# A change to a kernel

A Trainium2 kernel in raw Bass. Each change is traced through the code before it is run; then its result is given, and at the end why.

## The inputs

From the reference program:

~~~python
kernel_name = 'mk_adj_resnorm_d4_adj_r2_0cf339'
~~~

The reference program's inputs, by name, type and shape:

~~~text
x: float32 [32, 256, 128]
adj: float32 [256, 256]
L0_gnn_W1: float32 [256, 128]
L0_gnn_b1: float32 [256]
L0_gnn_g1: float32 [256]
L0_gnn_be1: float32 [256]
L0_gnn_W2: float32 [128, 256]
L0_gnn_b2: float32 [128]
L0_gnn_g2: float32 [128]
L0_gnn_be2: float32 [128]
L1_gnn_W_lin: float32 [128, 128]
L1_gnn_W_val: float32 [128, 128]
L1_gnn_a: float32 [4, 32]
L1_gnn_W_out: float32 [128, 128]
L1_gnn_src: int32 [256]
L1_gnn_dst: int32 [256]
L2_gnn_W1: float32 [128, 256]
L2_gnn_W2: float32 [256, 512]
L2_gnn_W3: float32 [512, 128]
L3_gnn_W: float32 [128, 128]
L3_gnn_a: float32 [256, 1]
~~~

## The kernel

This version passes the check below. Parts that the changes do not touch are left out, as marked.

~~~python
from contextlib import ExitStack
import concourse.bass as bass
from concourse import mybir
F32 = mybir.dt.float32
F32R = mybir.dt.float32r
I32 = mybir.dt.int32
ALU = mybir.AluOpType
ACT = mybir.ActivationFunctionType
AX_X = mybir.AxisListType.X
P = 128
B, N, D = 32, 256, 128
T = N // P
E = 256
ET = E // P
# ... lines 15 to 18 left out
GA, GB = H2A // P, H2B // P
Q = B // 2
IT = Q // 2
W = 2 * N
# ... lines 23 to 27 left out
def build(nc, x, adj, adj_t, w1_t, w2_t, bn_cols, wv_t, wq_t, a_head, wo_t, src,
          dst, edge_cols, l2w1, l2w2, l2w3, l3w, l3a, l3w_t, out):
    ctx = ExitStack()
    with ctx:
        def sb(name, shape, dt=F32, scope=ctx):
            return scope.enter_context(nc.sbuf_tensor(name, shape, dt))
        def sem(name):
            return ctx.enter_context(nc.semaphore(name))
        def hilo(name, shape, scope=ctx):
            return sb(name + "_hi", shape, F32R, scope), sb(name + "_lo", shape, F32R, scope)
        psum = ctx.enter_context(nc.psum_tensor("psum", [P, 8, 512], F32))
        def bank(k, n=1):
            return psum[:, k:k + n, :]
        def gathered_bank(s):
            return bank(2 + 2 * s, 2)
        def in_turn(*makers):
            made = []
            for k, make in enumerate(makers):
                scope = ctx if k == len(makers) - 1 else ExitStack()
                made.append(make(scope))
                if scope is not ctx:
                    scope.close()
            return made
# ... lines 51 to 86 left out
        xn = keep_x[:].rearrange("p q (t j d) -> p q t j d", t=T, j=2)
        oraw = keep_x
        s_adj, s_small, s_edge, s_wts = sem("in_adj"), sem("in_small"), sem("in_edge"), sem("in_weights")
        pz = sem("constants")
        dc, pc = sem("setup_chain_vector"), sem("setup_chain_pool")
# ... lines 92 to 102 left out
        ob = sb("ob", [P, 2, T, 2, D], scope=scope_o)
# ... lines 104 to 113 left out
        def wait_apart(eng, own, signal, value):
            if not isinstance(value, int):
                value = eng.snap(value)
            eng.wait_ge(own, 1)
            eng.wait_ge(signal, value)
# ... lines 119 to 121 left out
        class LayerNorm:
            def __init__(self, tag):
                names = ("added", "stats", "mean", "var", "rstd", "done")
                self.added, self.stats, self.mean, self.var, self.rstd, self.done = (sem(f"ln{tag}_{k}") for k in names)
                self.st = sb(f"ln{tag}_st", [P, 2, 4, 6])
# ... lines 127 to 133 stand in the diff
                for k in range(4):
                    i = dve.bn_stats(ln.st[:, s, k, :], y(s, k // 2, k % 2))
            i.then_inc(ln.stats, 2)
            wait_apart(dve, dc, ln.stats, 2 * p + 2)
            for s in range(2):
                for k in range(4):
                    i = dve.bn_aggr(ln.ag[:, s, k, :], ln.st[:, s, k, :])
# ... lines 141 to 152 stand in the diff
                           ACT.Sqrt, bias=eps[:]).then_inc(ln.var, 1)
        def ln_rstd(dve, p, ln):
            dve.wait_ge(ln.var, p + 1)
            dve.reciprocal(ln.r[:], ln.v[:]).then_inc(ln.rstd, 1)
        def ln_apply(dve, y, dst_of, p, s, ln):
            dve.wait_ge(ln.rstd, p + 1)
# ... lines 159 to 164 stand in the diff
            pe.matmul(o, lhs[0], rhs[1], start=False, stop=False)
            return pe.matmul(o, lhs[1], rhs[0], start=False, stop=stop)
        bnt_ready, t1_done = sem("bnt_ready"), sem("t1_done")
        x1_hi, x1_lo = sem("x1_hi"), sem("x1_lo")
        g_done, g_out, e_done = sem("g_done"), sem("g_out"), sem("e_done")
        z_done, z_ready, l_ready = sem("z_done"), sem("z_ready"), sem("l_ready")
        ve_done, ve_out = sem("ve_done"), sem("ve_out")
        x_in2 = [sem("x_again0"), sem("x_again1")]
        sm = sem("softmax_chain")
        sm_exp, sm_t1, sm_t2 = sem("softmax_exp"), sem("scores_turned"), sem("attn_turned")
        wv_ready, wv_hi_ok, wv_lo_ok, y1_done, y1_out, o1_done = sem("wv_ready"), sem("wv_hi_ok"), sem("wv_lo_ok"), sem("y1_done"), sem("y1_out"), sem("o1_done")
# ... lines 176 to 179 left out
        h2_done, h2_out = sem("h2_done"), sem("h2_out")
        s3_done, s3_hi, s3_lo = sem("s3_done"), sem("s3_hi"), sem("s3_lo")
        o2_done = sem("o2_done")
        x3_ready, t3_done, xt3_out = sem("x3_ready"), sem("t3_done"), sem("xt3_out")
        s2_done, s1_out, tm_done, m_step = sem("s2_done"), sem("s1_out"), sem("tm_done"), sem("m_step")
        zt_ready, lk_ready, ex_ready = sem("zt_ready"), sem("lk_ready"), sem("ex_ready")
        exr_done, ext_hi_ok, ext_lo_ok = sem("ex_turned"), sem("ext_hi_ok"), sem("ext_lo_ok")
# ... lines 187 to 192 stand in the diff
                               lambda c: hilo("pt", [P, 2, W], c), lambda c: hilo("s3", [P, 2, T, 2, D], c))
        x3_lo, l1 = in_turn(lambda c: sb("x3_lo", [P, 2, T, 2, D], F32R, c), lambda c: sb("l1", [P, 2, W], scope=c))
        setup1 = ExitStack()
        edge_i = sb("edge_i", [P, 2, E], I32, scope=setup1)
# ... lines 197 to 211 left out
        x1s = hilo("x1s", [P, 2, T, 2, D])
        z1 = sb("z1", [P, 2, W])
# ... lines 214 to 218 left out
        prod = sb("prod", [P, T, E], scope=setup2)
        diff = sb("diff", [P, 2, E], scope=setup2)
        sq = sb("sq", [P, T, N], scope=setup2)
        adj_dst = sb("adj_dst", [P, T, E], scope=setup2)
        setup2.close()
        xs = hilo("xs", [P, 2, T, 2, D])
        wv = sb("wv", [P, 2, ET, 2, D])
        sc, x3 = in_turn(lambda c: sb("sc", [P, 4, E], scope=c), lambda c: sb("x3", [P, 2, T, 2, D], scope=c))
        ecol_i = sb("ecol_i", [P, 2, ET], I32)
        ecol_f = sb("ecol_f", [P, 2, ET])
        key_col = sb("key_col", [P, ET])
        rank = sb("rank", [P, ET])
        sorted_col = sb("sorted_col", [P, ET])
        dinv = sb("dinv", [P, T])
        root = sb("root", [P, T])
        soft = sb("soft", [P, 2, 4, N])
        m3 = sb("m3", [P, 2, 4])
        s1c = sb("s1c", [P, 2, 4])
        zm = sb("zm", [P, 3, 2, 4])
        rs = sb("rs", [P, 2, 4])
        ri = sb("ri", [P, 2, 4])
        scope0 = ExitStack()
        hraw = sb("hraw", [P, H0 // P, Q, W], scope=scope0)
        scope0.close()
        vall = sb("vall", [P, ET, B, D])
# ... lines 244 to 249 left out
        HALF = P // 2
        SM_STEPS, SM_EXP, SM_RESULT = 10, 5, 9
        block = ctx.enter_context(nc.Block())
        @block.sync
        def _(sp):
            sp.dma_start(adj_sb, adj.rearrange("(t p) m -> p t m", p=P)).then_inc(s_adj, 16)
            sp.dma_start(adjt_sb, adj_t.rearrange("(t p) m -> p t m", p=P)).then_inc(s_adj, 16)
            def load_x(s, q, to):
                sp.dma_start(xin[:, s, 0, :, :], x_nat[:, 0, bass.ds(2 * q, 2), :]).then_inc(to[s], 16)
                sp.dma_start(xin[:, s, 1, :, :], x_nat[:, 1, bass.ds(2 * q, 2), :]).then_inc(to[s], 16)
# ... lines 260 to 272 left out
            sp.wait_ge(x0_lo, Q)
            load_x(0, 0, x_in2)
            load_x(1, 1, x_in2)
            with sp.Fori(1, IT) as p:
                for s in range(2):
                    sp.wait_ge(ln0.added, 2 * p + s - 1)
                    load_x(s, 2 * p + s, x_in2)
            with sp.Fori(0, IT) as p:
                for s in range(2):
                    sp.wait_ge(ln3.done, 2 * p + s + 1)
                    for t in range(T):
                        sp.dma_start(out_nat[:, t, bass.ds(4 * p + 2 * s, 2), :], ob[:, s, t, :, :]).then_inc(stored[s], 16)
# ... lines 285 to 287 left out
        def _(pool):
# ... lines 289 to 343 left out
            pool.tensor_tensor(wgt[1][:], sq[:], wgt[0][:], ALU.subtract).then_inc(wgt_ready, 1)
# ... lines 345 to 353 left out
            pool.tensor_tensor(diff[:, 0, 1:E], sorted_bc[:, 0, 1:E], sorted_bc[:, 0, 0:E - 1], ALU.subtract)
            link(pool.tensor_tensor(diff[:, 1, 0:E - 1], sorted_bc[:, 0, 1:E], sorted_bc[:, 0, 0:E - 1], ALU.subtract))
            link(pool.tensor_scalar(same[:], diff[:], 0.0, None, ALU.is_equal))
            pool.tensor_scalar(reset[:], same[:], 1.0, BIG, ALU.subtract, ALU.mult)
# ... lines 358 to 379 stand in the diff
                v = vall[:, :, bass.ds(2 * q, 2), :].rearrange("p t j (h c) -> p t (j h) c", c=DH)
                w = wv[:, s].rearrange("p t j (h c) -> p t (j h) c", c=DH)
                for t in range(ET):
                    a = attn_t[:, t, bass.ds(2 * HEADS * q, 2 * HEADS)].unsqueeze(2).broadcast_to([P, 2 * HEADS, DH])
                    i = pool.tensor_tensor(w[:, t], v[:, t], a, ALU.mult)
                i.then_inc(wv_ready, 1)
            def split_x(p, s, first):
                q = 2 * p + s
                pool.wait_ge(ln1.done, q + 1)
                if not first:
                    pool.wait_ge(pt_done, q - 1)
                pool.tensor_copy(xs[0][:, s], xn[:, q]).then_inc(xs_hi, 1)
                wait_apart(pool, pz, xs_hi, q + 1)
                pool.tensor_tensor(xs[1][:, s], xn[:, q], xs[0][:, s], ALU.subtract).then_inc(xs_lo, 1)
            def take_x3(p, first):
                for s in range(2):
                    q = 2 * p + s
                    pool.wait_ge(ln2.done, q + 1)
                    if not first:
                        pool.wait_ge(t3_done, q - 1)
                    pool.tensor_copy(x3[:, s], xn[:, q]).then_inc(x3_ready, 1)
            def split_x3(p, first):
                for s in range(2):
                    q = 2 * p + s
                    if not first:
                        wait_apart(pool, pz, ax_done, q - 1)
                    pool.tensor_copy(x3_hi[:, s], xn[:, q]).then_inc(x3_hi_ok, 1)
                    wait_apart(pool, pz, x3_hi_ok, q + 1)
                    pool.tensor_tensor(x3_lo[:, s], xn[:, q], x3_hi[:, s], ALU.subtract).then_inc(x3_lo_ok, 1)
            def step(p, two_ahead=True, ahead=True, behind=True, two_behind=True):
                if two_ahead:
                    for s in range(2):
                        weigh(s, 2 * (p + 2) + s, False)
                if behind:
                    ln_power(pool, p - 1, ln2)
                if ahead:
                    ln_power(pool, p + 1, ln1)
                if behind:
                    take_x3(p - 1, not two_behind)
                if ahead:
                    split_x(p + 1, 0, False)
                if two_behind:
                    ln_power(pool, p - 2, ln3)
                if ahead:
                    split_x(p + 1, 1, False)
                if behind:
                    split_x3(p - 1, not two_behind)
# ... lines 427 to 449 left out
        def _(dve):
# ... lines 451 to 495 left out
            def h_stats(p):
                for s in range(2):
                    q = 2 * p + s
                    wait_apart(dve, dc, h_out, q + 1)
# ... lines 500 to 505 left out
            dve.tensor_reduce(rank[:], less[:], AX_X, ALU.add).then_inc(ranks_ready, 1)
# ... lines 507 to 514 left out
            dve.wait_ge(h_stat, Q)
# ... lines 516 to 520 left out
            def coefficients(ks, stats, bias, gamma, beta, turn):
                mean, rstd, scale, shift = (bco[:, c, ks] for c in range(4))
# ... lines 523 to 535 left out
            with dve.Fori(0, IT) as p:
                for s in range(2):
                    q = 2 * p + s
                    dve.wait_ge(o_done, q + 1)
                    dve.tensor_copy(oraw[:, q, :], bank(s)[:, 0, :]).then_inc(o_out, 1)
                    wait_apart(dve, dc, o_out, q + 1)
                    dve.bn_stats(bst2[:, q, :], oraw[:, q, :]).then_inc(o_stat, 1)
# ... lines 543 to 550 stand in the diff
                ln_stats(dve, row(p), p, ln)
                ln_var_eps(dve, p, ln)
            def apply(p, ln):
                for s in range(2):
                    ln_apply(dve, row(p), lambda t, j: row(p)(s, t, j), p, s, ln)
            def sum0(p):
                for s in range(2):
                    q = 2 * p + s
                    dve.wait_ge(t1_done, q + 1)
                    dve.wait_ge(x_in2[s], 32 * (p + 1))
                    dve.tensor_tensor(xn[:, q], bank(s)[:, 0, :].rearrange("p (t j d) -> p t j d", t=T, j=2),
                                      xin[:, s], ALU.add).then_inc(ln0.added, 1)
            def leaky(p):
                for s in range(2):
# ... lines 565 to 572 stand in the diff
                ins.then_inc(sm, 1)
                dve.wait_ge(sm, ss[0])
            score, fwd, top, expo = (sc[0:HALF, k, :] for k in range(4))
            rev = slice(None, None, -1)
            def take_scores(half):
                dve.wait_ge(e_done, (half + 1) * Q // 2)
                sm_link(dve.tensor_copy(esb[:, half], bank(7)[:, 0, 0:2 * P].rearrange(
                    "p (t c) -> p t c", t=ET)[:, :, half * HALF:(half + 1) * HALF]))
            def maxima(half):
                dve.wait_ge(sm_t1, half + 1)
                dve.wait_ge(log_ready, 1)
                sm_link(dve.tensor_tensor(score, bank(6)[0:HALF, 0, 0:E], log_a[0:HALF], ALU.add))
                sm_link(dve.tensor_tensor_scan(fwd, reset[0:HALF, 0, :], score, -BIG, ALU.add, ALU.max))
                sm_link(dve.tensor_tensor_scan(top[:, rev], reset[0:HALF, 1, rev], fwd[:, rev], -BIG, ALU.add, ALU.max))
                sm_link(dve.tensor_tensor(score, score, top, ALU.subtract))
            def normalize(half):
                dve.wait_ge(sm_exp, half + 1)
                sm_link(dve.tensor_tensor_scan(fwd, same[0:HALF, 0, :], expo, 0.0, ALU.mult, ALU.add))
                sm_link(dve.tensor_tensor_scan(top[:, rev], reset[0:HALF, 1, rev], fwd[:, rev], -BIG, ALU.add, ALU.max))
                sm_link(dve.reciprocal(fwd, top))
                sm_link(dve.tensor_tensor(score, expo, fwd, ALU.mult))
            def take_attention(half):
# ... lines 595 to 621 stand in the diff
                dve.tensor_tensor(wv_lo[:, s], wv[:, s], wv_hi[:, s], ALU.subtract).then_inc(wv_lo_ok, 1)
            def both_low(p):
                for s in range(2):
                    weighted_low(p, s)
            both_low(0)
            leaky(IT - 1)
            def add(p, s, done, psum_bank, ln):
                q = 2 * p + s
                dve.wait_ge(done, q + 1)
                dve.tensor_tensor(xn[:, q], bank(psum_bank)[:, 0, :].rearrange("p (t j d) -> p t j d", t=T, j=2), xn[:, q],
                                  ALU.add).then_inc(ln.added, 1)
            def pt_low(p, s):
                dve.wait_ge(pt_hi, 2 * p + s + 1)
                dve.tensor_tensor(pt[1][:, s, :], bank(4 + s)[:, 0, :], pt[0][:, s, :], ALU.subtract).then_inc(pt_lo, 1)
            def h1_low(p, s):
                dve.wait_ge(h1_hi, 2 * p + s + 1)
                dve.scalar_tensor_tensor(out=h1[1][:, s].rearrange("p j t f -> p (j t f)"),
                                         in0=bank(2 * s, 2).rearrange("p k c -> p (k c)"), scalar=0.0,
                                         in1=h1[0][:, s].rearrange("p j t f -> p (j t f)"),
                                         op0=ALU.max, op1=ALU.subtract).then_inc(h1_lo, 1)
            def qt_low(p, s):
                dve.wait_ge(qt_hi, 2 * p + s + 1)
                dve.tensor_tensor(qt[1][:, s], bank(2 * s, 2), qt[0][:, s], ALU.subtract).then_inc(qt_lo, 1)
            def s3_low(p, s):
                dve.wait_ge(s3_hi, 2 * p + s + 1)
                dve.tensor_tensor(s3[1][:, s], bank(s)[:, 0, :].rearrange("p (t j d) -> p t j d", t=T, j=2),
                                  s3[0][:, s], ALU.subtract).then_inc(s3_lo, 1)
            def scores3(p):
# ... lines 650 to 660 left out
                dve.tensor_tensor(zm[:, 0], m3[:], s1c[:], ALU.add).then_inc(m_step, 1)
                dve.wait_ge(m_step, 3 * p + 1)
                dve.scalar_tensor_tensor(out=zm[:, 1], in0=zm[:, 0], scalar=SLOPE, in1=zm[:, 0],
                                         op0=ALU.mult, op1=ALU.max).then_inc(m_step, 1)
                dve.wait_ge(m_step, 3 * p + 2)
                dve.tensor_scalar(zm[:, 2], zm[:, 1], -1.0, None, ALU.mult).then_inc(m_step, 1)
            def leaky3(p):
                for s in range(2):
                    dve.wait_ge(zt_ready, 2 * p + s + 1)
                    z = soft[:, s].rearrange("p k n -> p (k n)")
                    dve.scalar_tensor_tensor(out=z, in0=z, scalar=SLOPE, in1=z, op0=ALU.mult, op1=ALU.max).then_inc(lk_ready, 1)
            def turned_low(p, slots=(0, 1)):
                for s in slots:
                    dve.wait_ge(ext_hi_ok, 2 * p + s + 1)
                    dve.tensor_tensor(ext_lo[:, s].rearrange("p j t n -> p (j t n)"),
                                      bank(2 * s, 2).rearrange("p k c -> p (k c)"),
                                      ext_hi[:, s].rearrange("p j t n -> p (j t n)"), ALU.subtract).then_inc(ext_lo_ok, 1)
            def weights3(p, first):
                if not first:
                    dve.wait_ge(ln3.added, 2 * p)
                dve.wait_ge(ex_ready, 2 * p + 2)
                dve.reciprocal(ri[:], rs[:]).then_inc(r_step, 1)
            def sum3(p, first):
                dve.wait_ge(r_step, p + 1)
                for s in range(2):
# ... lines 686 to 689 left out
                    for t in range(T):
                        for j in range(2):
                            k = 2 * t + j
                            i = dve.scalar_tensor_tensor(
# ... lines 694 to 712 stand in the diff
                if behind:
                    variance(p - 1, ln2, not two_behind)
                if two_behind:
# ... lines 716 to 723 left out
                if two_behind:
                    sum3(p - 2, layer2_first(p))
                    ln_stats(dve, last_sum, p - 2, ln3)
                    ln_var_eps(dve, p - 2, ln3)
# ... lines 728 to 733 stand in the diff
                    leaky3(p - 1)
                for s in range(2):
                    add(p, s, o2_done, 2 + s, ln2)
            def norm3(p):
                for s in range(2):
# ... lines 739 to 754 stand in the diff
            step(IT - 2, two_ahead=False)
            step(IT - 1, two_ahead=False, ahead=False)
            variance(IT - 1, ln2, False)
# ... lines 758 to 774 left out
        def _(act):
            def x0_high(p):
                for s in range(2):
                    act.wait_ge(x_in[s], 32 * (p + 1))
                    act.activation(x0[0][:, s], xin[:, s], ACT.Copy).then_inc(x0_hi, 1)
            def agg_high(p):
                for s in range(2):
                    act.wait_ge(agg_done, 2 * p + s + 1)
                    act.activation(aggt[0][:, s, :], bank(s)[:, 0, :], ACT.Copy).then_inc(agg_hi, 1)
            def h_raw(p):
                for s in range(2):
                    q = 2 * p + s
                    act.wait_ge(h_done, q + 1)
                    act.activation(hraw[:, :, q, :], bank(2 + 2 * s, 2), ACT.Copy).then_inc(h_out, 1)
            act.wait_ge(deg_done, 1)
            act.activation(root_bc[:], bank(0)[:, 0, 0:N], ACT.Sqrt)
            act.activation(root[:], bank(1)[:, 0, 0:T], ACT.Sqrt).then_inc(deg_root, 1)
# ... lines 792 to 801 left out
            act.activation(sorted_col[:], bank(7)[:, 0, 0:ET], ACT.Copy).then_inc(sorted_out, 1)
            def bn_sqrt(ks, turn):
                act.wait_ge(bn_var, turn)
                act.activation(bco[:, 1, ks], bagg[:, ks, 1], ACT.Sqrt, bias=eps[:]).then_inc(bn_root, 1)
# ... lines 806 to 812 left out
            act.activation(adj_dst[:], bank(6)[:, 0, :].rearrange("p (t e) -> p t e", t=T), ACT.Copy).then_inc(adj_dst_out, 1)
            bn_sqrt(slice(2, 3), 2)
            act.wait_ge(bn2_ready, 1)
            def bn_out(p, first):
                for s in range(2):
                    q = 2 * p + s
                    if not first:
                        act.wait_ge(t1_done, q - 1)
                    act.activation(bnt[:, s, :], oraw[:, q, :], ACT.Identity, bias=bco[:, 3, 2:3], scale=bco[:, 2, 2:3]).then_inc(bnt_ready, 1)
            def gathered(p):
# ... lines 823 to 836 stand in the diff
            act.wait_ge(a_edge_done, 1)
            act.activation(log_a[:], bank(6)[:, 0, 0:E], ACT.Ln, bias=log_eps[:]).then_inc(log_ready, 1)
            def softmax_exp(half):
                act.wait_ge(sm, half * SM_STEPS + SM_EXP)
                act.activation(sc[0:HALF, 3, :], sc[0:HALF, 0, :], ACT.Exp).then_inc(sm_exp, 1)
            def weighted_high(p, s, first):
                act.wait_ge(wv_ready, 2 * p + s + 1)
                if not first:
                    act.wait_ge(y1_done, 2 * p + s - 1)
                act.activation(wv_hi[:, s], wv[:, s], ACT.Copy).then_inc(wv_hi_ok, 1)
# ... lines 847 to 869 stand in the diff
            def h1_high(p, s):
                act.wait_ge(h1_done, 2 * p + s + 1)
                act.activation(h1[0][:, s].rearrange("p j t f -> p (j t f)"), bank(2 * s, 2).rearrange("p k c -> p (k c)"),
                               ACT.Relu).then_inc(h1_hi, 1)
            def qt_high(p, s):
                act.wait_ge(qt_done, 2 * p + s + 1)
                act.activation(qt[0][:, s], bank(2 * s, 2), ACT.Copy).then_inc(qt_hi, 1)
            def h2_relu(p, s, g):
                act.wait_ge(h2_done, GB * (2 * p + s) + g + 1)
                act.activation(h2[:, s, g, :], bank(4 + g)[:, 0, :], ACT.Relu).then_inc(h2_out, 1)
            def s3_high(p, s):
                act.wait_ge(s3_done, 2 * p + s + 1)
                act.activation(s3[0][:, s], bank(s)[:, 0, :].rearrange("p (t j d) -> p t j d", t=T, j=2),
                               ACT.Copy).then_inc(s3_hi, 1)
            def turned3(p):
                for s in range(2):
                    act.wait_ge(t3_done, 2 * p + s + 1)
                    act.activation(xt3[:, s, :], bank(4 + s)[:, 0, :], ACT.Copy).then_inc(xt3_out, 1)
# ... lines 888 to 901 left out
            def turned_exps(p, s):
                act.wait_ge(exr_done, 2 * p + s + 1)
                act.activation(ext_hi[:, s].rearrange("p j t n -> p (j t n)"),
                               bank(2 * s, 2).rearrange("p k c -> p (k c)"), ACT.Copy).then_inc(ext_hi_ok, 1)
            def attended(p, s):
                act.wait_ge(ax_done, 2 * p + s + 1)
                act.activation(axt[:, s, :], bank(2 * s)[:, 0, :], ACT.Copy).then_inc(ax_out, 1)
            def step(p, two_ahead=True, ahead=True, behind=True, two_behind=True):
                for s in range(2):
                    pt_high(p, s)
                for s in range(2):
                    if two_behind:
                        exps(p - 2, s)
                    if ahead:
                        y1_turned(p + 1, s, 6 + s)
                    h1_high(p, s)
                for s in range(2):
                    qt_high(p, s)
                if two_ahead:
                    for s in range(2):
                        weighted_high(p + 2, s, False)
                for s in range(2):
                    if two_behind:
                        turned_exps(p - 2, s)
                    for g in range(2):
                        h2_relu(p, 0, 2 * s + g)
                for s in range(2):
                    h2_relu(p, 1, s)
                    if two_behind:
                        attended(p - 2, s)
                for g in range(2, GB):
                    h2_relu(p, 1, g)
                s3_high(p, 0)
                if behind:
                    turned3(p - 1)
                s3_high(p, 1)
# ... lines 938 to 943 stand in the diff
            step(IT - 2, two_ahead=False)
            step(IT - 1, two_ahead=False, ahead=False)
            for p in (IT - 2, IT - 1):
# ... lines 947 to 956 left out
        def _(pe):
# ... lines 958 to 1018 left out
            def turn_out(p, first):
                for s in range(2):
                    q = 2 * p + s
                    pe.wait_ge(bnt_ready, q + 1)
                    if not first:
                        pe.wait_ge(ln0.added, q - 1)
                    for t in range(T):
                        for j in range(2):
                            k = 2 * t + j
                            i = pe.transpose(bank(s)[:, 0, k * P:(k + 1) * P], bnt[:, s, j * N + t * P:j * N + (t + 1) * P], ident[:])
                    i.then_inc(t1_done, 1)
            def gather(p, first):
                for s in range(2):
                    q = 2 * p + s
                    pe.wait_ge(x1_lo, q + 1)
                    if not first:
                        pe.wait_ge(z_ready, q - 1)
                        pe.wait_ge(ve_out, q - 1)
                    for j in range(2):
                        for n, (t, h) in enumerate((t, h) for t in range(T) for h in range(2)):
                            i = pe.matmul(gathered_bank(s)[:, j, :], x1s[h][:, s, t, j, :],
                                          sel[:, t].rearrange("p k e -> p (k e)"), start=(n == 0), stop=(n == 3))
                    i.then_inc(g_done, 1)
            def project(p):
                for s in range(2):
                    pe.wait_ge(g_out, 2 * p + s + 1)
                    pe.matmul(bank(2 + 2 * s)[:, 0, :], wvq[:, 1, :], g1[:, s, :, 0, :], start=True, stop=True).then_inc(z_done, 1)
                    for e in range(ET):
                        for j in range(2):
                            k = 2 * e + j
                            i = pe.matmul(bank(3 + 2 * s)[:, 0, k * D:(k + 1) * D], g1[:, s, j, 1, e * P:(e + 1) * P],
                                          wvq[:, 0, :], start=True, stop=True)
                    i.then_inc(ve_done, 1)
            def score(p):
                for s in range(2):
                    q = 2 * p + s
                    pe.wait_ge(l_ready, q + 1)
                    for e in range(ET):
                        for j in range(2):
                            i = pe.matmul(bank(7)[:, 0, bass.ds(e * P + HEADS * (2 * q + j), HEADS)],
                                          l1[:, s, j * E + e * P:j * E + (e + 1) * P], head_a[:], start=True, stop=True)
                    i.then_inc(e_done, 1)
            turn_out(0, True)
            turn_out(1, False)
            pe.wait_ge(picked, 1)
            for t in range(T):
                i = pe.matmul(bank(6)[:, 0, 0:E], ones[:], prod[:, t, :], start=(t == 0), stop=(t == T - 1))
# ... lines 1066 to 1071 stand in the diff
                pe.wait_ge(log_ready, 1)
                for t in range(ET):
                    i = pe.transpose(bank(6)[0:HALF, 0, t * P:(t + 1) * P], esb[:, half, t, :], ident[:])
                i.then_inc(sm_t1, 1)
            def turn_attention(half):
                pe.wait_ge(sm, half * SM_STEPS + SM_RESULT)
                for t in range(ET):
# ... lines 1079 to 1098 stand in the diff
                    for n, (e, h) in enumerate((e, h) for e in range(ET) for h in (wv_hi, wv_lo)):
                        i = pe.matmul(bank(psum_bank)[:, 0, j * N:(j + 1) * N], h[:, s, e, j, :], sel_src_t[:, e, :],
                                      start=(n == 0), stop=(n == 3))
                i.then_inc(y1_done, 1)
            def output1(p, s, psum_bank):
                pe.wait_ge(y1_out, 2 * p + s + 1)
                for t in range(T):
                    for j in range(2):
                        k = 2 * t + j
                        c = j * N + t * P
                        i = pe.matmul(bank(psum_bank)[:, 0, k * D:(k + 1) * D], y1t[:, s, c:c + P], wot[:], start=True, stop=True)
                i.then_inc(o1_done, 1)
# ... lines 1111 to 1139 left out
            def narrow(p, s):
                pe.wait_ge(h2_out, GB * (2 * p + s + 1))
# ... lines 1142 to 1194 left out
            def step(p, first=False, ahead=True, behind=True, two_behind=True, beside=None):
                for s in range(2):
                    if two_behind:
                        pe.wait_ge(tm_done, 2 * (p - 2) + s + 1)
# ... lines 1199 to 1208 stand in the diff
                            pe.wait_ge(s3_lo, 2 * p)
                        else:
                            pe.wait_ge(ln2.added, 2 * p)
# ... lines 1212 to 1216 left out
                for s in range(2):
# ... lines 1218 to 1220 left out
                    if s == 0 and ahead:
                        pe.wait_ge(ln1.added, 2 * (p + 2))
                    for g in range(2):
                        hidden2(p, 0, 2 * s + g)
                for s in range(2):
                    pe.wait_ge(h2_out, GB * 2 * p + s + 1)
# ... lines 1227 to 1229 left out
                for g in range(2, GB):
                    if two_behind:
                        output3(p - 2, g - 2)
# ... lines 1233 to 1238 stand in the diff
                        turn3(p - 1, s)
                if two_behind:
                    pe.wait_ge(ln3.added, 2 * (p - 1))
                narrow(p, 1)
                if behind:
                    for s in range(2):
                        scores3(p - 1, s)
                for s in range(2):
# ... lines 1247 to 1266 stand in the diff
            pe.wait_ge(ln2.added, Q)
            pe.wait_ge(tm_done, Q - 2)
            for s in range(2):
# ... lines 1270 to 1278 left out
            pe.wait_ge(ln3.added, Q - 2)
# ... lines 1280 to 1309 left out
~~~

## The check

Each version is built for the chip and then run in the instruction-level simulator with its race detector on. The run must end, and the outputs must be finite and agree with the reference within bounds. A version can fail by a data race, a semaphore race, a deadlock, NaN or inf, wrong values, a read of memory that it has not written, or a refusal by the build. The simulator fills memory that was never written with NaN and refuses most reads of bytes that still belong to an earlier tile. The race detector takes semaphore waits and drains, with what follows from them, as order. Queue order serves between TensorE's matmuls and transposes, except in the row-tile case below; on another engine it does not order a compute instruction's write after an earlier compute instruction's read, whatever the distance. It also counts as data races, when nothing orders them, two engines on one PSUM bank and 32-partition quadrant, reads included; two matmuls from different row tiles of one tiling mode into one bank and quadrant; and two Pool instructions in which different Q7 cores both read or both write the same 16 partitions, the cores being counted from each operand's start partition. A wait on an engine's compute instruction covers its earlier compute instructions. Most reads of SBUF or PSUM bytes last written under another tensor's name are refused, padding included.

## Change 1, to the kernel above

~~~diff
--- before.py
+++ after.py
@@ -127,7 +127,11 @@
                 self.ag = sb(f"ln{tag}_ag", [P, 2, 4, 2])
                 self.v = sb(f"ln{tag}_v", [P, 2, 4])
                 self.r = sb(f"ln{tag}_r", [P, 2, 4])
+                self.m = sb(f"ln{tag}_m", [P, 2, 4])
+                self.b = sb(f"ln{tag}_b", [P, 2, 4])
+                self.root = sem(f"ln{tag}_root")
         ln0, ln1, ln2, ln3 = (LayerNorm(k) for k in range(4))
+        ln0_done = [sem("ln0_done0"), sem("ln0_done1")]
         def ln_stats(dve, y, p, ln):
             wait_apart(dve, dc, ln.added, 2 * p + 2)
             for s in range(2):
@@ -141,12 +145,17 @@
             i.then_inc(ln.mean, 1)
         def ln_var_eps(dve, p, ln):
             dve.wait_ge(ln.mean, p + 1)
+            dve.tensor_scalar(ln.m[:].rearrange("p s k -> p (s k)"), ln.ag[:].rearrange("p s k c -> p (s k) c")[:, :, 0],
+                              -1.0, None, ALU.mult)
             dve.tensor_scalar(ln.v[:].rearrange("p s k -> p (s k)"), ln.ag[:].rearrange("p s k c -> p (s k) c")[:, :, 1],
                               LN_EPS, None, ALU.add).then_inc(ln.var, 1)
         def ln_power(pool, p, ln):
             pool.wait_ge(ln.var, p + 1)
             pool.tensor_tensor(ln.r[:].rearrange("p s k -> p (s k)"), ln.v[:].rearrange("p s k -> p (s k)"), mhalf[:],
-                               ALU.pow).then_inc(ln.rstd, 1)
+                               ALU.pow).then_inc(ln.root, 1)
+            pool.wait_ge(ln.root, p + 1)
+            pool.tensor_tensor(ln.b[:].rearrange("p s k -> p (s k)"), ln.m[:].rearrange("p s k -> p (s k)"),
+                               ln.r[:].rearrange("p s k -> p (s k)"), ALU.mult).then_inc(ln.rstd, 1)
         def ln_root(act, p, ln):
             act.wait_ge(ln.mean, p + 1)
             act.activation(ln.v[:].rearrange("p s k -> p (s k)"), ln.ag[:].rearrange("p s k c -> p (s k) c")[:, :, 1],
@@ -159,6 +168,12 @@
             for k in range(4):
                 i = dve.tensor_scalar(dst_of(k // 2, k % 2), y(s, k // 2, k % 2), ln.ag[:, s, k, 0:1],
                                       ln.r[:, s, k:k + 1], ALU.subtract, ALU.mult)
+            i.then_inc(ln.done, 1)
+        def ln_scale(act, y, p, s, ln):
+            act.wait_ge(ln.rstd, p + 1)
+            for k in range(4):
+                i = act.activation(y(s, k // 2, k % 2), y(s, k // 2, k % 2), ACT.Identity, bias=ln.b[:, s, k:k + 1],
+                                   scale=ln.r[:, s, k:k + 1])
             i.then_inc(ln.done, 1)
         def three(pe, o, lhs, rhs, start, stop):
             pe.matmul(o, lhs[0], rhs[0], start=start, stop=False)
@@ -187,6 +202,10 @@
         x3_hi_ok, x3_lo_ok = sem("x3_hi_ok"), sem("x3_lo_ok")
         ax_done, ax_out, o3_done, r_step = sem("ax_done"), sem("ax_out"), sem("o3_done"), sem("r_step")
         stored = [sem("stored0"), sem("stored1")]
+        def row(p):
+            return lambda s, t, j: xn[:, 2 * p + s, t, j, :]
+        def last_sum(s, t, j):
+            return ob[:, s, t, j, :]
         x_nat = x.rearrange("b (t n) d -> n t b d", n=P)
         out_nat = out.rearrange("b (t n) d -> n t b d", n=P)
         aggt, pt, s3 = in_turn(lambda c: hilo("aggt", [P, 2, W], c),
@@ -358,22 +377,24 @@
             pool.tensor_scalar(wa2_bc[:], ones[:], wa[:, 1:2], None, ALU.mult).then_inc(wa2_ready, 1)
             pool.wait_ge(adj_dst_out, 1)
             pool.tensor_tensor(prod[:], adj_dst[:], ssrc[:], ALU.mult).then_inc(picked, 1)
-            def split_x1(p, first):
-                for s in range(2):
-                    q = 2 * p + s
-                    pool.wait_ge(ln0.done, q + 1)
-                    if not first:
-                        pool.wait_ge(g_done, q - 1)
-                    pool.tensor_copy(x1s[0][:, s], xn[:, q]).then_inc(x1_hi, 1)
-                    wait_apart(pool, pz, x1_hi, q + 1)
-                    pool.tensor_tensor(x1s[1][:, s], xn[:, q], x1s[0][:, s], ALU.subtract).then_inc(x1_lo, 1)
+            def split_x1(p, s, first):
+                q = 2 * p + s
+                pool.wait_ge(ln0_done[s], q + 1)
+                if not first:
+                    pool.wait_ge(g_done, q - 1)
+                pool.tensor_copy(x1s[0][:, s], xn[:, q]).then_inc(x1_hi, 1)
+                wait_apart(pool, pz, x1_hi, q + 1)
+                pool.tensor_tensor(x1s[1][:, s], xn[:, q], x1s[0][:, s], ALU.subtract).then_inc(x1_lo, 1)
             ln_power(pool, 0, ln0)
-            split_x1(0, True)
+            for s in range(2):
+                split_x1(0, s, True)
+            ln_power(pool, 1, ln0)
             with pool.Fori(1, IT - 1) as p:
-                ln_power(pool, p, ln0)
-                split_x1(p, False)
-            ln_power(pool, IT - 1, ln0)
-            split_x1(IT - 1, False)
+                split_x1(p, 0, False)
+                ln_power(pool, p + 1, ln0)
+                split_x1(p, 1, False)
+            for s in range(2):
+                split_x1(IT - 1, s, False)
             def weigh(s, q, first):
                 if not first:
                     pool.wait_ge(wv_lo_ok, q - 1)
@@ -543,8 +564,6 @@
             dve.wait_ge(o_stat, Q)
             coefficients(slice(2, 3), [bst2[:].rearrange("p q c -> p (q c)")],
                          bnp[:, 6:7], bnp[:, 7:8], bnp[:, 8:9], 2).then_inc(bn2_ready, 1)
-            def row(p):
-                return lambda s, t, j: xn[:, 2 * p + s, t, j, :]
             def variance(p, ln, first):
                 if not first:
                     wait_apart(dve, dc, ln.done, 2 * p)
@@ -565,8 +584,19 @@
                     dve.wait_ge(z_ready, 2 * p + s + 1)
                     dve.scalar_tensor_tensor(out=l1[:, s, :], in0=z1[:, s, :], scalar=SLOPE, in1=z1[:, s, :],
                                              op0=ALU.mult, op1=ALU.max).then_inc(l_ready, 1)
+            def variance0(p, first):
+                if not first:
+                    for s in range(2):
+                        wait_apart(dve, dc, ln0_done[s], 2 * p)
+                ln_stats(dve, row(p), p, ln0)
+                ln_var_eps(dve, p, ln0)
+            def apply0(p):
+                dve.wait_ge(ln0.rstd, p + 1)
+                for k in range(4):
+                    y = row(p)(0, k // 2, k % 2)
+                    i = dve.tensor_scalar(y, y, ln0.ag[:, 0, k, 0:1], ln0.r[:, 0, k:k + 1], ALU.subtract, ALU.mult)
+                i.then_inc(ln0_done[0], 2)
             dve.wait_ge(o_done, Q)
-            sum0(0)
             ss = [0]
             def sm_link(ins):
                 ss[0] += 1
@@ -595,27 +625,30 @@
                 dve.wait_ge(sm_t2, half + 1)
                 sm_link(dve.tensor_copy(attn_t[:, :, half * HALF:(half + 1) * HALF],
                                         bank(6)[:, 0, 0:ET * HALF].rearrange("p (t c) -> p t c", t=ET)))
-            def body(p, first=False, behind=True):
-                variance(p, ln0, first)
+            def body(p, behind=True):
+                variance0(p + 2, False)
                 if behind:
-                    leaky(p - 2)
-                sum0(p + 1)
-                apply(p, ln0)
-            body(0, True, behind=False)
-            body(1, behind=False)
-            with dve.Fori(2, IT // 2 + 2) as p:
+                    leaky(p - 1)
+                sum0(p + 3)
+                apply0(p + 2)
+            sum0(0)
+            variance0(0, True)
+            sum0(1)
+            apply0(0)
+            variance0(1, False)
+            sum0(2)
+            apply0(1)
+            body(0, False)
+            with dve.Fori(1, IT - 3) as p:
                 body(p)
             take_scores(0)
-            variance(IT - 2, ln0, False)
             leaky(IT - 4)
-            sum0(IT - 1)
+            variance0(IT - 1, False)
             maxima(0)
-            apply(IT - 2, ln0)
+            apply0(IT - 1)
+            leaky(IT - 3)
             normalize(0)
-            variance(IT - 1, ln0, False)
-            leaky(IT - 3)
             take_attention(0)
-            apply(IT - 1, ln0)
             leaky(IT - 2)
             def weighted_low(p, s):
                 dve.wait_ge(wv_hi_ok, 2 * p + s + 1)
@@ -694,19 +727,17 @@
                                 out=ob[:, s, t, j, :], in0=bank(2 * s + 1)[:, 0, k * D:(k + 1) * D], scalar=ri[:, s, k:k + 1],
                                 in1=xn[:, q, t, j, :], op0=ALU.mult, op1=ALU.add)
                     i.then_inc(ln3.added, 1)
-            def last_sum(s, t, j):
-                return ob[:, s, t, j, :]
-            def step(p, two_ahead=True, ahead=True, behind=True, two_behind=True, beside=None):
+            def step(p, two_ahead=True, ahead=True, behind=True, two_behind=True, between=None, beside=None):
                 for s in range(2):
                     pt_low(p, s)
-                if beside:
-                    beside(1)
                 for s in range(2):
                     h1_low(p, s)
                 for s in range(2):
                     if ahead:
                         add(p + 1, s, o1_done, 4 + s, ln1)
                     qt_low(p, s)
+                if between:
+                    between(1)
                 if two_ahead:
                     for s in range(2):
                         weighted_low(p + 2, s)
@@ -728,6 +759,8 @@
                 s3_low(p, 0)
                 if two_behind:
                     norm3(p - 2)
+                if beside:
+                    beside(1)
                 s3_low(p, 1)
                 if behind:
                     scores3(p - 1)
@@ -739,16 +772,14 @@
                     ln_apply(dve, last_sum, lambda t, j: last_sum(s, t, j), p, s, ln3)
             def layer2_first(p):
                 return isinstance(p, int) and p == 2
-            for s in range(2):
-                add(0, s, o1_done, s, ln1)
+            add(0, 0, o1_done, 1, ln1)
+            add(0, 1, o1_done, 6, ln1)
             variance(0, ln1, True)
             take_scores(1)
+            both_low(1)
             apply(0, ln1)
-            maxima(1)
-            both_low(1)
-            normalize(1)
-            step(0, behind=False, two_behind=False, beside=take_attention)
-            step(1, two_behind=False)
+            step(0, behind=False, two_behind=False, beside=maxima)
+            step(1, two_behind=False, between=normalize, beside=take_attention)
             step(2)
             with dve.Fori(3, IT - 2) as p:
                 step(p)
@@ -823,14 +854,19 @@
                 for s in range(2):
                     act.wait_ge(g_done, 2 * p + s + 1)
                     act.activation(g1[:, s].rearrange("p j k e -> p j (k e)"), gathered_bank(s), ACT.Copy).then_inc(g_out, 1)
-            def projected(p):
-                for s in range(2):
-                    q = 2 * p + s
-                    act.wait_ge(z_done, q + 1)
-                    act.activation(z1[:, s, :], bank(2 + 2 * s)[:, 0, :], ACT.Copy).then_inc(z_ready, 1)
-                    act.wait_ge(ve_done, q + 1)
-                    act.activation(vall[:, :, bass.ds(2 * q, 2), :],
-                                   bank(3 + 2 * s)[:, 0, :].rearrange("p (t j d) -> p t j d", t=ET, j=2), ACT.Copy).then_inc(ve_out, 1)
+            def projected(p, s):
+                q = 2 * p + s
+                act.wait_ge(z_done, q + 1)
+                act.activation(z1[:, s, :], bank(2 + 2 * s)[:, 0, :], ACT.Copy).then_inc(z_ready, 1)
+                act.wait_ge(ve_done, q + 1)
+                act.activation(vall[:, :, bass.ds(2 * q, 2), :],
+                               bank(3 + 2 * s)[:, 0, :].rearrange("p (t j d) -> p t j d", t=ET, j=2), ACT.Copy).then_inc(ve_out, 1)
+            def scale0(p):
+                act.wait_ge(ln0.rstd, p + 1)
+                for k in range(4):
+                    y = row(p)(1, k // 2, k % 2)
+                    i = act.activation(y, y, ACT.Identity, bias=ln0.b[:, 1, k:k + 1], scale=ln0.r[:, 1, k:k + 1])
+                i.then_inc(ln0_done[1], 2)
             act.preload_act_table_set("natural_log_exp_and_others")
             for p in range(3):
                 bn_out(p, p == 0)
@@ -847,23 +883,34 @@
             def y1_turned(p, s, psum_bank):
                 act.wait_ge(y1_done, 2 * p + s + 1)
                 act.activation(y1t[:, s, :], bank(psum_bank)[:, 0, :], ACT.Copy).then_inc(y1_out, 1)
-            with act.Fori(0, IT - 3) as p:
+            scale0(0)
+            bn_out(3, False)
+            scale0(1)
+            with act.Fori(0, IT - 4) as p:
                 gathered(p)
-                bn_out(p + 3, False)
-                projected(p)
-            gathered(IT - 3)
-            projected(IT - 3)
-            softmax_exp(0)
-            for p in range(IT - 2, IT):
+                bn_out(p + 4, False)
+                scale0(p + 2)
+                for s in range(2):
+                    projected(p, s)
+            for p in (IT - 4, IT - 3):
                 gathered(p)
-                projected(p)
+                scale0(p + 2)
+                for s in range(2):
+                    projected(p, s)
+                    if (p, s) == (IT - 3, 0):
+                        softmax_exp(0)
+            gathered(IT - 2)
+            for s in range(2):
+                projected(IT - 2, s)
+            gathered(IT - 1)
             for s in range(2):
                 weighted_high(0, s, True)
-            for s in range(2):
-                y1_turned(0, s, 6)
+            y1_turned(0, 0, 6)
+            y1_turned(0, 1, 0)
+            for s in range(2):
+                projected(IT - 1, s)
             for s in range(2):
                 weighted_high(1, s, False)
-            softmax_exp(1)
             def pt_high(p, s):
                 act.wait_ge(pt_done, 2 * p + s + 1)
                 act.activation(pt[0][:, s, :], bank(4 + s)[:, 0, :], ACT.Copy).then_inc(pt_hi, 1)
@@ -938,6 +985,7 @@
                 if behind:
                     sum_scores(p - 1)
             step(0, behind=False, two_behind=False)
+            softmax_exp(1)
             step(1, two_behind=False)
             with act.Fori(2, IT - 2) as p:
                 step(p)
@@ -1066,6 +1114,7 @@
             i.then_inc(a_edge_done, 1)
             turn_out(2, False)
             gather(0, True)
+            turn_out(3, False)
             project(0)
             def turn_scores(half):
                 pe.wait_ge(sm, half * SM_STEPS + 1)
@@ -1079,20 +1128,20 @@
                     i = pe.transpose(bank(6)[:, 0, t * HALF:(t + 1) * HALF], sc[0:HALF, 0, t * P:(t + 1) * P],
                                      ident[0:HALF, 0:HALF])
                 i.then_inc(sm_t2, 1)
-            def body(p, beside=None, ahead=True):
-                if ahead:
-                    turn_out(p + 2, False)
+            with pe.Fori(1, IT - 3) as p:
                 gather(p, False)
-                if beside:
-                    beside(0)
+                turn_out(p + 3, False)
                 score(p - 1)
                 project(p)
-            with pe.Fori(1, IT - 3) as p:
-                body(p)
-            body(IT - 3, turn_scores)
-            body(IT - 2, ahead=False)
+            gather(IT - 3, False)
+            turn_scores(0)
+            score(IT - 4)
+            project(IT - 3)
+            gather(IT - 2, False)
+            score(IT - 3)
+            project(IT - 2)
             turn_attention(0)
-            body(IT - 1, ahead=False)
+            gather(IT - 1, False)
             def attend1(p, s, psum_bank):
                 pe.wait_ge(wv_lo_ok, 2 * p + s + 1)
                 for j in range(2):
@@ -1199,10 +1248,8 @@
                     elif not first:
                         pe.wait_ge(h2_out, GB * 2 * p)
                     mix_x(p, s)
-                if beside:
-                    beside(1)
-                for s in range(2):
-                    if ahead:
+                for s in range(2):
+                    if ahead and not first:
                         attend1(p + 1, s, 6 + s)
                     if not first:
                         if s == 0:
@@ -1233,6 +1280,9 @@
                     pe.wait_ge(h2_out, GB * 2 * p + g + 1)
                     hidden2(p, 1, g)
                 narrow(p, 0)
+                if beside:
+                    pe.wait_ge(h2_out, GB * (2 * p + 1) + 3)
+                    beside(1)
                 if behind:
                     pe.wait_ge(h2_out, GB * (2 * p + 1) + 2)
                     for s in range(2):
@@ -1247,20 +1297,22 @@
                     mix_out(p, s)
             pe.wait_ge(sm, SM_STEPS)
             attend1(0, 0, 6)
+            score(IT - 2)
+            pe.wait_ge(ln0.added, Q)
+            attend1(0, 1, 0)
+            project(IT - 1)
+            output1(0, 0, 1)
+            output1(0, 1, 6)
             score(IT - 1)
-            pe.wait_ge(ln0.added, Q)
-            output1(0, 0, 0)
-            attend1(0, 1, 6)
-            output1(0, 1, 1)
+            pe.wait_ge(ln1.added, 2)
+            attend1(1, 0, 6)
+            pe.wait_ge(sm, SM_STEPS + 1)
+            attend1(1, 1, 7)
             pe.wait_ge(ve_out, Q)
             pe.wait_ge(wgt_ready, 1)
-            turn_scores(1)
-            def last_attention(half):
-                turn_attention(half)
-                pe.wait_ge(sm, 2 * SM_STEPS)
-            step(0, first=True, behind=False, two_behind=False, beside=last_attention)
+            step(0, first=True, behind=False, two_behind=False, beside=turn_scores)
             pe.wait_ge(wa2_ready, 1)
-            step(1, two_behind=False)
+            step(1, two_behind=False, beside=turn_attention)
             with pe.Fori(2, IT - 1) as p:
                 step(p)
             step(IT - 1, ahead=False)
~~~

### Trace

1. Hunks in order.
 - LayerNorm gains `m`, `b` and `root`; `ln0_done[0..1]` is new.
 - `ln_var_eps` writes `m`. `ln_power` makes `r`, then `b = m*r`. `ln_scale` is defined and `row`/`last_sum` move up.
 - Pool `split_x1` goes per slot, with `ln_power` one trip ahead.
 - DVE gets `variance0`/`apply0` and a new loop. Layer 2's `step` takes `between`/`beside`; the first adds use banks 1 and 6.
 - ACT gets `scale0`, and `projected` goes per slot. `softmax_exp(1)` moves behind `step(0)`.
 - PE runs `turn_out` three ahead, has a new prologue for layer 1's output, and runs `turn_scores`/`turn_attention` of half 1 late in steps 0 and 1.

2. Sizes: Q = 16, IT = 8. The eight new [P,2,4] fp32 tensors take 32 bytes each, 256 bytes per partition. Six semaphores are added. The full totals are not printed.

3. Is the scaling right and legal? `m` = -mean and `b` = -mean*r, so Identity gives x*r - mean*r. The Trainium skill's "ScalarE: Activation LUTs" page allows scale and bias as [128,1] pointer operands. Pool reads its own `r` only after `pool.wait_ge(ln.root, p + 1)`, and `ln.var` covers the earlier write of `m`.

4. Can `b`, `r` or `m` be overwritten while in use? `variance0(p)` waits for both `ln0_done[s]` ≥ 2p. That covers ACT's `scale0(p-1)` and DVE's `apply0(p-1)`, and both of those waited for Pool's `rstd`. Pool rewrites them only after `ln0.var` reaches p+1, so the reuse is ordered.

5. Counts of `ln0_done`: each trip adds 2. `split_x1(p,0)` waits for 2p+1 and `split_x1(p,1)` for 2p+2; both pass only at 2p+2. At p=0 the values are 1 and 2, at p=7 they are 15 and 16. Each semaphore has one producer.

6. Does the layer 1 start deadlock?
 - DVE: sum0(0), variance0(0), sum0(1), apply0(0), variance0(1), sum0(2), apply0(1), body(0).
 - ACT: scale0(0), bn_out(3), scale0(1), then gathered(0), bn_out(4), scale0(2), projected(0).
 - PE `turn_out(3)` needs `ln0.added` at 5 and 6, from sum0(2). That needs variance0(1), which needs scale0(0), and ACT reaches scale0(0) without `turn_out(3)`. The start drains.

7. Middle trip p=3: DVE does variance0(5), leaky(2), sum0(6), apply0(5). PE does gather(3), turn_out(6), score(2), project(3). bn_out(6) came in ACT's trip 2, and leaky(2) needs projected(2), also trip 2. ACT's scale0(5) needs Pool's ln_power(5), behind split_x1(4,0), whose `g_done` of 7 comes from gather(3). No cycle appears.

8. End of layer 1: body(4) is the last DVE trip, with sum0(7) and apply0(6). Then take_scores(0) sees `e_done` = 8 from score(3), and PE's score(4) stands behind turn_scores(0), so bank 7 is not shared. softmax_exp(0) waits for sm = 5, which maxima(0) gives before apply0(7) and leaky(5). `leaky` covers 0 to 7 once each. project(p) always follows score(p-1), so `l1` and `z1` are reused in order.

9. Prologue of the output: bank 6 holds attend1(0,0), and output1(0,1,6) follows `y1_out` ≥ 2. Bank 0 is written after `ln0.added` = Q. attend1(1,0,6) waits for `ln1.added` = 2, and attend1(1,1,7) waits for sm = 11, after take_scores(1) read bank 7. Pool's waits before its first `weigh` are left out, so whether it needs all of `ve_out` cannot be read here.

10. Half 1 of the softmax. take_scores(1) makes sm 11 before step 0. PE's turn_scores(1) comes late in step 0, behind `h2_out` for group 2, and maxima(1) makes 15. ACT's softmax_exp(1) follows its step(0). normalize(1) runs in DVE's step(1), making 19. turn_attention(1) comes late in PE's step(1), and take_attention(1) makes 20. The PSUM bank is free: take_attention(1) precedes `s3_low(1,1)`, whose `s3_lo` later PE work needs.

11. What memory do these steps use? `sc`, allocated by `sc, x3 = in_turn(lambda c: sb("sc", [P, 4, E], scope=c), lambda c: sb("x3", [P, 2, T, 2, D], scope=c))`. `in_turn` closes the scope of `sc` before making `x3`. Both are 1024 fp32, 4096 bytes per partition, at one address. `x3[:, 0]` covers `sc` rows 0 and 1; `x3[:, 1]` covers rows 2 and 3.

12. When is `x3` first written? Pool's step(1) has behind=True and calls `take_x3(0, True)`: `pool.wait_ge(ln2.done, q + 1)` with q=0, and no `t3_done` wait on the first call. Then comes `pool.tensor_copy(x3[:, s], xn[:, q])`. In the old order half 1 of `sc` ended inside step(0), before `x3` existed.

13. Does something hold that write behind PE's read of `sc[0:HALF, 0, ...]` in turn_attention(1)? The printed tail of DVE's step is s3_low(p,0), norm3, `beside(1)`, s3_low(p,1), scores3(p-1). scores3(0) consumes what PE's turn3(0) derives from `x3`, so the normalization raising `ln2.done` lies earlier, among the omitted lines after `variance(p - 1, ln2, ...)`. That is before take_attention(1) waits for `sm_t2`. So the release of Pool does not include PE's read.

14. Could PE order it the other way? turn3(0) follows `beside(1)` on PE, but it is a consumer of `x3_ready` and does not gate Pool's first copy. PE's transpose waits for `sm` ≥ 19 and `h2_out` ≥ GB*3+3, neither depending on Pool's copy. Pool's copy and PE's read of the same bytes are unordered both ways.

15. Likely timing: `ln2.done` for pair 0 comes mid-step, while turn_attention(1) stands after most of hidden2(1,1,..). Pool may well write first, and PE would then read bytes last written as `x3`. The cause is the missing order. The similar pair `l1`/`x3_lo` is safe: score(7), the last read of `l1`, precedes PE's step(0).

16. Weighing: layer 1's reordering closes. The certain fault on the printed lines is the shared `sc`/`x3` storage in step 1, first met as an unordered PE read against a Pool write. A hidden Pool wait giving a deadlock is a lesser possibility. The forecast is a data race.

Verdict before the run: it fails with a data race (chance of passing: 8 in 100).

### Result

The version failed with a data race.

~~~text
RaceCondition: Single-core race (core 0)
WRITE(x3) without proper synchronization with prior op READ(sc) which is PE instruction #1116, but this WRITE is only synchronized with PE instructions through #1051.
Prior Instruction I-4315 :  PE Matmult wait:S[softmax_chain]>=19 out=[dt.float32@psum_set+3072:[[4096, 128], [1, 64]]] in=[dt.float32@ident_set:[[128, 64], [1, 64]], dt.float32@sc_set:[[1024, 64], [1, 128]]] start_tensor_calc=True stop_tensor_calc=True is_transpose=True tile_size=(64, 128) tile_position=(0, 0) 
Current Instruction I-406 :  PL TensorCopy wait:S[ln2_done]>=1 out=[dt.float32@x3_set:[[1024, 128], [1, 512]]] in=[dt.float32@keep_x_set:[[8192, 128], [1, 512]]]  update:S[x3_ready]++1
~~~

## Trying a fix

Steps 11 to 14 found this. The prior operation, PE #1116 with its wait for `softmax_chain` at 19, is `turn_attention(1)` reading `sc`. The current one, Pool's I-406, is the first `x3` copy: its `ln2_done` wait reaches only PE #1051. A first-call wait for 20 orders it, and also covers half 1 of `attn_t`.

~~~diff
--- before.py
+++ after.py
@@ -414,4 +414,6 @@
                 pool.tensor_tensor(xs[1][:, s], xn[:, q], xs[0][:, s], ALU.subtract).then_inc(xs_lo, 1)
             def take_x3(p, first):
+                if first:
+                    pool.wait_ge(sm, 2 * SM_STEPS)
                 for s in range(2):
                     q = 2 * p + s
~~~

`sm` reaches 20 only when `take_attention(1)` completes after `sm_t2`, so PE's read precedes both copies. Pool has by then issued step 1's `weigh` and both `ln_power` calls, which DVE needs, and `turn3(0)` stands behind `beside(1)`, so no printed wait closes a cycle. The same wait covers step 2's `weigh` of the second half of `attn_t`. The left-out lines of the steps may hide a deadlock or a second race. Chance of passing: 80 in 100.

The patched version passed the check.

The run confirms that the added wait removes the race and closes no cycle; the patched version was not run on a chip. The patch cures the fault. For `sc` alone, `pool.wait_ge(sm_t2, 2)` in the same place would do; waiting for `take_attention(1)` also orders `weigh`'s later read of `attn_t`, which no run tested alone. It gives up the overlap of Pool's first `x3` copies, and of the `split_x` calls behind them, with half 1's turn.

## Why change 1 failed

The rule comes from the code and the message: storage reused under another name needs its new write ordered behind the last read. Before the change, `last_attention` ran in step 0 and PE then waited for `2 * SM_STEPS` there, after `mix_x` but ahead of pair 0's `mix_out`.

A chip would be exposed too: its engines are ordered only by semaphores, so Pool could overwrite weights that PE has yet to transpose.

The trace in hindsight. The forecast was right, and steps 11 to 14 decided it.

Step 10 is incomplete in its support: "The PSUM bank is free: take_attention(1) precedes `s3_low(1,1)`, whose `s3_lo` later PE work needs". In the failing version PE's `scores3(0)` comes before `mix_out` with no printed `s3_lo` or sm 20 wait. In the patched version it likely stands behind sm 20 through `x3_ready` and `turn3(0)`. Whether it uses bank 6 rests on left-out lines.

Step 4 is wrong for one tensor in "Pool rewrites them": DVE writes `m`, in `ln_var_eps`. The reuse is still ordered, because `variance0` waits for both `ln0_done` first. Step 13 rested on unseen lines for where `ln2.done` is raised; the message supports it. Step 9's doubt about Pool's waits before `weigh` showed no fault in the run of the patched version.

To carry over. When work on a buffer is moved later, find which tensor reuses its bytes and check that the wait before that tensor's first write covers the moved last read. Check the PSUM bank of the moved work against the same engine's next writes in its new place too.
